# Complex-power feature generation, rotary attention, squared-ReLU MLP and routed experts

A Trainium2 kernel in raw Bass, and a series of changes to it. Each change is traced through the code, then its result is given.

The kernel first generates `h_feat` in `GROUPS` = 16 groups: dve builds complex factors in `low`, `high` and `gain`, act copies them with sign changes into the `hi` partitions and the `second` columns, dve multiplies them into `prod`, pe contracts `prod` into the two `misc` PSUM tensors, and act copies the result out. Every engine then runs `steps`, a software pipeline over `CH` = 16 slices of 256 tokens, in which a step works on several neighbouring slices at once. Pe fills the two `misc` tensors in turn with transposes and projections, while act and dve empty them and raise `taken`. Attention uses queries and keys split into bf16 parts, a row maximum taken by dve from a first score pass, and exponentials taken by act from a second pass. Semaphores order the engines, with most of the pipeline's waits written as counts per slice, and tokens that are routed get a final expert loop.

## The inputs

The reference program's inputs, by name, type and shape:

~~~text
x: float32 [16, 256, 64, 2]
L0_tok_log_dt: float32 [256]
L0_tok_inv_A_real: float32 [256, 64]
L0_tok_A_imag: float32 [256, 64]
L0_tok_B_ri: float32 [256, 64, 2]
L0_attn_Wq: float32 [256, 256]
L0_attn_bq: float32 [256]
L0_attn_Wk: float32 [64, 256]
L0_attn_bk: float32 [64]
L0_attn_Wv: float32 [64, 256]
L0_attn_bv: float32 [64]
L0_attn_Wo: float32 [256, 256]
L0_attn_bo: float32 [256]
L0_ffn_Ws1: float32 [256, 128]
L0_ffn_Ws2: float32 [128, 256]
L0_ffn_W1: float32 [8, 256, 128]
L0_ffn_W2: float32 [8, 128, 256]
L0_ffn_Wr: float32 [256, 8]
~~~

## The kernel

This version passes the check below. Parts that the changes do not touch are left out, as marked.

~~~python
from contextlib import ExitStack
import numpy as np
import concourse.bass as bass
from concourse import mybir
F32 = mybir.dt.float32
BF16 = mybir.dt.bfloat16
I32 = mybir.dt.int32
ACT = mybir.ActivationFunctionType
ALU = mybir.AluOpType
AX = mybir.AxisListType
P = 128
CH, SEQ, NS = 16, 256, 64
D = 256
TT = SEQ // P
A_N, B_N = 4, 64
NH, NKV, HD = 16, 4, 16
GQ = NH // NKV
QK_COLS = (NH + NKV) * HD
QKV = QK_COLS + NKV * HD
COL = 32
STACK = 6 * HD
KROWS = STACK + 3
UNITS = NH // 2
SCALE = 1.0 / float(np.sqrt(HD))
EPS = 1e-5
FF = 128
NE = 8
GH = 8
GROUPS = P // GH
GC = 2 * GH * B_N
class Batch:
    def __init__(self, base, half, shift):
        self.n = base + shift if isinstance(base, int) else base + shift
        self.static = isinstance(base, int)
        self.parity = shift % 2 if not self.static else self.n % 2
        self.half = half + shift // 2 if not self.static else self.n // 2
        self.back = lambda k: Batch(base, half, shift - k)
    @property
    def real(self):
        return not self.static or 0 <= self.n < CH
    def index(self):
        return slice(self.n, self.n + 1) if self.static else bass.ds(self.n, 1)
def steps(eng, step):
    for s in range(-3, 2):
        step(Batch(s, None, 0))
    with eng.Fori(1, CH // 2 - 2) as i:
        for par in range(2):
            step(Batch(2 * i, i, par))
    for s in range(CH - 4, CH + 1):
        step(Batch(s, None, 0))
def vit_block_kernel(nc, xh, log_dt, pole, wqkv, bqkv, wo, bo, ws1, ws2, w1, w2, wr,
                     cos_t, sin_t, ident_d, out):
    with ExitStack() as ctx:
        def sb(name, shape, dt=F32):
            return ctx.enter_context(nc.sbuf_tensor(name, shape, dt))
        def sem(name):
            return ctx.enter_context(nc.semaphore(name))
# ... lines 58 to 61 left out
        x2_keep = nc.dram_tensor("x2_keep", [CH, P, 2 * SEQ], F32, kind="Internal").ap()
# ... lines 63 to 97 left out
        HH = SEQ // 2
        def family(m, at, src, width=SEQ):
            return src[:, at:at + 2 * width * m].rearrange("p (m r h) -> p m r h", m=m, r=2)
# ... lines 101 to 136 left out
        max_ps = ctx.enter_context(nc.psum_tensor("max_ps", [P, 2, 512], F32))
        exp_ps = ctx.enter_context(nc.psum_tensor("exp_ps", [P, 2, 512], F32))
        ctx_ps = [ctx.enter_context(nc.psum_tensor(f"ctx_ps{i}", [P, 512], F32)) for i in range(2)]
        misc = [ctx.enter_context(nc.psum_tensor(f"misc{i}", [P, 512], F32)) for i in range(2)]
# ... lines 141 to 153 left out
        FILLS = list(shift_of)
# ... lines 155 to 179 left out
        def settle(eng):
            eng.wait_ge(ld_id, 16)
        def stacks(t):
            def heads(lo, n):
                return rope_sum[:, t, HD * lo:HD * (lo + n)].rearrange("p (n o d) -> p n o d", n=n, o=1)
            return (q_parts[:, t].rearrange("p n (k d) -> p n k d", k=6),
                    k_parts[:, t, :, 0:STACK].rearrange("p n (k d) -> p n k d", k=6),
                    heads(0, NH), heads(NH, NKV))
        def if_routed(eng):
            eng.wait_ge(counted, 1)
            rows = eng.value_load(routed_n[0:1, 0:1], min_val=0, max_val=P)
            return eng.If(rows > 0)
        def before(name, s):
            at = FILLS.index(name)
            for k in range(2, 2 * len(FILLS) + 1, 2):
                i = at - k
                other = FILLS[i % len(FILLS)]
                b = s.back(-(i // len(FILLS)) - shift_of[other])
                if b.real:
                    return other, b
            return None, None
        @block.sync
        def _(sp):
            for half in range(2):
                sp.dma_start(par_sb[NS * half:NS * (half + 1), 0, :],
                             log_dt[half:half + 1].to_broadcast([NS, HH])).then_inc(ld_dt, 16)
            sp.dma_start(par_sb[:, 1:5, :], pole).then_inc(ld_par, 16)
            sp.dma_start(ca, xh.rearrange("r n c h -> (r n) c h")).then_inc(ld_c, 16)
# ... lines 208 to 210 left out
            sp.dma_start(wqkv_sb[:], wqkv.rearrange("(k p) n -> p k n", p=P)).then_inc(ld_w, 16)
            sp.dma_start(wo_sb[:], wo.rearrange("(k p) n -> p k n", p=P)).then_inc(ld_w, 16)
            sp.dma_start(ws1_sb[:], ws1.rearrange("(k p) n -> p k n", p=P)).then_inc(ld_w, 16)
            sp.dma_start(ws2_sb[:], ws2).then_inc(ld_w, 16)
            sp.dma_start(wr_sb[:], wr.rearrange("(k p) n -> p k n", p=P)).then_inc(ld_w, 16)
            sp.dma_start(bqkv_sb[:], bqkv.to_broadcast([P, QKV])).then_inc(ld_w, 16)
            sp.dma_start(bo_sb[:], bo.to_broadcast([P, D])).then_inc(ld_w, 16)
            sp.dma_start(cos_sb[:], cos_t.rearrange("(t p) d -> p t d", p=P)).then_inc(ld_w, 16)
            sp.dma_start(sin_sb[:], sin_t.rearrange("(t p) d -> p t d", p=P)).then_inc(ld_w, 16)
            def load_slice(b):
                if b.static and b.n < 2:
                    sp.wait_ge(gen_ev, GROUPS)
                else:
                    sp.wait_ge(filled["t1"], b.n - 1)
                sp.dma_start(h_slice[b.parity][:], h_feat[:, b.index()].rearrange("p c a t -> p (c a) t")) \
                    .then_inc(sliced[b.parity], 16)
            def step(s):
# ... lines 228 to 232 left out
                if b.real:
                    sp.wait_ge(taken["t6"], b.n + 1)
                    sp.dma_start(x2_keep[b.index()].rearrange("c p f -> p (c f)"),
                                 x2_t[b.parity][:].rearrange("p k t -> p (k t)")).then_inc(kept[b.parity], 16)
                    sp.wait_ge(taken["down"], b.n + 1)
                    sp.dma_start(out[b.index()].rearrange("c (t p) f -> p (c t) f", p=P),
                                 h_all[:, b.index()].rearrange("p c t f -> p (c t) f")) \
                        .then_inc(stored[b.parity], 16)
                if c1.real:
                    sp.wait_ge(mparted, c1.n + 1)
                    sp.wait_ge(copied[c1.parity], 48 * (c1.half + 1))
                    for k in range(3):
                        sp.dma_start(q_exp[c1.parity][STACK + k:STACK + k + 1], max_parts[c1.parity][:, k, :]) \
                            .then_inc(max_row[c1.parity], 16)
            steps(sp, step)
            sp.wait_ge(stored[0], 16 * CH // 2)
            sp.wait_ge(stored[1], 16 * CH // 2)
            sp.wait_ge(kept[0], 16 * CH // 2)
            sp.wait_ge(kept[1], 16 * CH // 2)
            with if_routed(sp):
                with sp.Fori(0, NE) as e:
                    sp.wait_ge(ex_add, e * CH + 1)
                    sp.dma_start(w1_e, w1[bass.ds(e, 1)].rearrange("e (k p) f -> p (e k) f", p=P)).then_inc(ex_w, 16)
                    sp.dma_start(w2_e, w2[bass.ds(e, 1)].rearrange("e f d -> f (e d)")).then_inc(ex_w, 16)
                    with sp.Fori(0, CH) as c:
                        sp.wait_ge(ex_add, e * CH + c + 1)
                        sp.dma_start(x2_e.rearrange("p k t -> p (k t)"),
                                     x2_keep[bass.ds(c, 1)].rearrange("c p f -> p (c f)")).then_inc(ex_x, 16)
                sp.wait_ge(ex_add, NE * CH + 1)
                sp.dma_start(out.rearrange("c (t p) f -> p (c t) f", p=P),
                             h_all[:].rearrange("p c t f -> p (c t) f")).then_inc(ex_out, 16)
                sp.wait_ge(ex_out, 16)
        @block.tensor
        def _(pe):
            def generate(half):
                r, l1, l2 = (prod[half][k].rearrange("p (h t m) -> p h t m", h=GH, t=2) for k in (0, 2, 3))
                for h in range(GH):
                    for n, l in enumerate((l1, l2)):
                        for t in range(2):
                            last = pe.matmul(misc[half][64 * t:64 * t + 64, 64 * h:64 * h + 64],
                                             r[:, h, t, :], l[:, h, t, :], start=(n == 0), stop=(n == 1))
                last.then_inc(gen_mm, 1)
            def group(g, half):
                pe.wait_ge(multiplied, 4 * g + 4)
                pe.wait_ge(summed, g + 1)
                if not (isinstance(g, int) and g < 2):
                    pe.wait_ge(gen_ev, g - 1)
                generate(half)
            for g in range(2):
                group(g, g)
            with pe.Fori(1, GROUPS // 2) as i:
                for half in range(2):
                    group(2 * i + half, half)
            pe.wait_ge(ld_id, 16)
            pe.wait_ge(ident_cast, 1)
            pe.wait_ge(ld_w, 16 * 9)
            pe.wait_ge(gen_ev, GROUPS)
            def bank(name, s):
                other, b = before(name, s)
                if other:
                    pe.wait_ge(taken[other], b.n + 1)
                return misc[FILLS.index(name) % 2]
            def transpose_tiles(dst, src):
                for t in range(TT):
                    for k in range(2):
                        last = pe.transpose(dst[:, 256 * k + P * t:256 * k + P * (t + 1)],
                                            src[:, t, P * k:P * (k + 1)], ident[:])
                return last
            def heads_of(u):
                return [(j * GQ + u // 2, j, i) for i, j in enumerate((2 * (u % 2), 2 * (u % 2) + 1))]
            def max_scores(b, u):
                if not b.real:
                    return
                if u == 0:
                    for name in ("q00", "q01", "q10", "q11", "k01"):
                        pe.wait_ge(taken[name], b.n + 1)
                if not (b.static and b.n == 0 and u == 0):
                    pe.wait_ge(max_red, UNITS * b.n + u)
                for n, j, i in heads_of(u):
                    for t in range(TT):
                        last = pe.matmul(max_ps[:, i, SEQ * t:SEQ * (t + 1)],
                                         q_max[b.parity][0:STACK, n, P * t:P * (t + 1)],
                                         k_max[b.parity][0:STACK, j, :], start=True, stop=True)
                last.then_inc(max_mm, 1)
            def exp_scores(s, u):
                if not s.real:
                    return
                if u == 0:
                    pe.wait_ge(copied[s.parity], 48 * (s.half + 1))
                    pe.wait_ge(max_row[s.parity], 48 * (s.half + 1))
                if not (s.static and s.n == 0 and u == 0):
                    pe.wait_ge(exp_done, UNITS * s.n + u)
                for n, j, i in heads_of(u):
                    for t in range(TT):
                        last = pe.matmul(exp_ps[:, i, SEQ * t:SEQ * (t + 1)],
                                         k_exp[s.parity][0:KROWS, j, P * t:P * (t + 1)],
                                         q_exp[s.parity][0:KROWS, n, :], start=True, stop=True)
                last.then_inc(exp_mm, 1)
            def values(b, g):
                if not b.real:
                    return
                pe.wait_ge(exp_done, UNITS * b.n + 2 * g + 2)
                if g % 2 == 0 and not (b.static and b.n == 0):
                    pe.wait_ge(ctx_out[g // 2], b.n)
                for t in range(TT):
                    for j in range(NKV):
                        last = pe.matmul(ctx_ps[g // 2][COL * j:COL * (j + 1), SEQ * (g % 2):SEQ * (g % 2 + 1)],
                                         v_exp[b.parity][:, t, j, :], probs[g % 2][:, j, SEQ * t:SEQ * (t + 1)],
                                         start=(t == 0), stop=(t == TT - 1))
                last.then_inc(pv_mm, 1)
            def fill(name, s):
# ... lines 344 to 395 left out
                elif name == "t6":
                    pe.wait_ge(xn2_done, b.n + 1)
                    last = transpose_tiles(dst, xn2)
                elif name == "up":
                    pe.wait_ge(taken["t6"], b.n + 1)
                    for k in range(2):
                        last = pe.matmul(dst[:, 0:SEQ], ws1_sb[:, k, :], x2_t[b.parity][:, k, :],
# ... lines 403 to 408 left out
                elif name == "router":
                    for t in range(TT):
                        for k in range(2):
                            last = pe.matmul(dst[:, NE * t:NE * (t + 1)], x2_t[b.parity][:, k, P * t:P * (t + 1)],
                                             wr_sb[:, k, :], start=(k == 0), stop=(k == 1))
                last.then_inc(filled[name], 1)
            def step(s):
                near, far = s.back(-1), s.back(-2)
                values(s.back(1), 3)
                max_scores(near, 2)
                exp_scores(s, 0)
                fill("t4a", s)
                fill("t4b", s)
                max_scores(near, 3)
                exp_scores(s, 1)
                fill("t5", s)
                max_scores(near, 4)
                values(s, 0)
                exp_scores(s, 2)
                fill("wo", s)
                max_scores(near, 5)
                exp_scores(s, 3)
                fill("q00", s)
# ... lines 432 to 455 left out
            pe.wait_ge(gated, 1)
            pe.wait_ge(taken["down"], CH)
            pe.wait_ge(taken["router"], CH)
            pe.wait_ge(taken["up"], CH)
# ... lines 460 to 479 left out
        def _(act):
            act.wait_ge(ld_par, 16)
            act.activation(par_sb[:, 1, :], par_sb[:, 1, :], ACT.Exp).then_inc(exp_par, 1)
            lo, hi = slice(0, NS), slice(NS, P)
            first, second = slice(0, HH), slice(HH, SEQ)
            act.wait_ge(firsts, 4)
            act.wait_ge(families, 1)
            act.copy(low[hi, 1:8, :, second], low[hi, 1:8, :, first]).then_inc(spread, 1)
            act.wait_ge(spread, 1)
            act.copy(low[hi, 1:8, :, first], low[lo, 1:8, :, first]).then_inc(spread, 1)
            act.wait_ge(families, 2)
            act.copy(high[hi, :, 0, second], high[hi, :, 1, first]).then_inc(spread, 1)
            act.mul(high[hi, :, 1, second], high[hi, :, 0, first], -1.0).then_inc(spread, 1)
            act.wait_ge(spread, 4)
            act.copy(high[hi, :, 0, first], high[lo, :, 1, first]).then_inc(spread, 1)
            act.mul(high[hi, :, 1, first], high[lo, :, 0, first], -1.0).then_inc(spread, 1)
            act.wait_ge(families, 3)
            act.mul(gain[hi, :, 0, second], gain[hi, :, 0, first], -1.0).then_inc(spread, 1)
            act.copy(gain[hi, :, 1, second], gain[hi, :, 1, first]).then_inc(spread, 1)
            act.wait_ge(spread, 8)
            act.mul(gain[hi, :, 0, first], gain[lo, :, 0, first], -1.0).then_inc(spread, 1)
            act.copy(gain[hi, :, 1, first], gain[lo, :, 1, first]).then_inc(spread, 1)
            act.wait_ge(spread, 10)
            act.copy(low[lo, 1:8, :, second], low[hi, 1:8, :, second]).then_inc(spread, 1)
            act.mul(high[lo, :, 0, second], high[hi, :, 1, second], -1.0).then_inc(spread, 1)
            act.copy(high[lo, :, 1, second], high[hi, :, 0, second]).then_inc(spread, 1)
            act.mul(gain[lo, :, 0, second], gain[hi, :, 0, second], -1.0).then_inc(spread, 1)
            act.copy(gain[lo, :, 1, second], gain[hi, :, 1, second]).then_inc(spread, 1)
            def group(g, half):
                act.wait_ge(gen_mm, g + 1)
                dst = h_feat[:, :, :, g * GH:(g + 1) * GH] if isinstance(g, int) else \
                    h_feat[:, :, :, bass.ds(g * GH, GH)]
                act.copy(dst.rearrange("p c a h -> p h (c a)"),
                         misc[half][:].rearrange("p (h m) -> p h m", h=GH)).then_inc(gen_ev, 1)
            with act.Fori(0, GROUPS // 2) as i:
                for half in range(2):
                    group(2 * i + half, half)
            def take(name, s):
                b = s.back(-shift_of[name])
                if not b.real:
                    return
                src = misc[FILLS.index(name) % 2]
                act.wait_ge(filled[name], b.n + 1)
                if name == "t1":
                    act.copy(h_all[:, b.index()].rearrange("p c t f -> p (c t f)"), src[:]) \
                        .then_inc(taken[name], 1)
                elif name == "t2":
                    if not (b.static and b.n == 0):
                        act.wait_ge(filled["qkv1"], b.n)
                    act.copy(x_t[:].rearrange("p k t -> p (k t)"), src[:]).then_inc(taken[name], 1)
                elif name in ("q00", "q01", "q10", "q11"):
                    t, half = int(name[1]), int(name[2])
                    if name == "q00" and not (b.static and b.n < 2):
                        act.wait_ge(copied[b.parity], 48 * b.half)
                        act.wait_ge(max_mm, UNITS * (b.n - 1))
                    act.copy(q_max[b.parity][0:STACK, NH // 2 * half:NH // 2 * (half + 1), P * t:P * (t + 1)],
                             src[:].bitcast(BF16)[0:STACK].rearrange("p (n t) -> p n t", t=P)) \
                        .then_inc(taken[name], 1)
                elif name == "k01":
                    act.copy(k_max[b.parity][0:KROWS].rearrange("p j t -> p (j t)"),
                             src[:].bitcast(BF16)[0:KROWS]).then_inc(taken[name], 1)
                elif name == "t5":
                    if not (b.static and b.n == 0):
                        act.wait_ge(filled["wo"], b.n)
                    act.copy(ctx_t[:].rearrange("p k t -> p (k t)"), src[:]).then_inc(taken[name], 1)
                elif name == "t6":
                    if not (b.static and b.n < 2):
                        act.wait_ge(filled["router"], b.n - 1)
                        act.wait_ge(kept[b.parity], 16 * b.half)
                    act.copy(x2_t[b.parity][:].rearrange("p k t -> p (k t)"), src[:]).then_inc(taken[name], 1)
                elif name == "up":
                    if not (b.static and b.n == 0):
                        act.wait_ge(squared, b.n)
                    act.activation(hid_relu[:], src[:, 0:SEQ], ACT.Relu).then_inc(taken[name], 1)
            def exponentials(s, u):
                if not s.real:
                    return
                act.wait_ge(exp_mm, UNITS * s.n + u + 1)
                g, half = u // 2, u % 2
                if half == 0 and not (s.static and 4 * s.n + g < 2):
                    act.wait_ge(pv_mm, 4 * s.n + g - 1)
                act.activation(probs[g % 2][:, 2 * half:2 * half + 2, :], exp_ps[:], ACT.Exp, scale=SCALE) \
                    .then_inc(exp_done, 1)
            def move_operands(b):
                if not b.real:
                    return
                for name in ("q00", "q01", "q10", "q11", "k01", "qkv1"):
                    act.wait_ge(taken[name], b.n + 1)
                if not (b.static and b.n < 2):
                    act.wait_ge(pv_mm, 4 * (b.n - 1))
                act.dma_start(q_exp[b.parity][0:STACK], q_max[b.parity][0:STACK]).then_inc(copied[b.parity], 16)
                act.dma_start(k_exp[b.parity][0:KROWS], k_max[b.parity][0:KROWS]).then_inc(copied[b.parity], 16)
                act.dma_start(v_exp[b.parity][:], v_max[b.parity][:]).then_inc(copied[b.parity], 16)
            def cast_first(b, t):
                if not b.real:
                    return
                act.wait_ge(roped, 2 * b.n + t + 1)
                if not (b.static and b.n == 0):
                    act.wait_ge(filled[f"q{t}1"], b.n)
                    act.wait_ge(filled["k01"], b.n)
                qs, ks, q, k = stacks(t)
                wide = lambda m, n: m.to_broadcast([P, m.shape[1], n, HD])
                act.copy(qs[:, :, 0:3], wide(q, 3)).then_inc(cast, 1)
                act.copy(ks[:, :, 0:4:3], wide(k, 2)).then_inc(cast, 1)
                act.copy(ks[:, :, 5:6], k).then_inc(cast, 1)
            def step(s):
                late = s.back(-2)
# ... lines 587 to 615 left out
        def _(pool):
# ... lines 617 to 631 left out
            pool.tensor_copy(ident_b[:], ident[:]).then_inc(ident_cast, 1)
            def inverse_std(b, k, ag, ve, rs, used):
                pool.wait_ge(ag, 2 * b.n + 2)
                if not (b.static and b.n == 0):
                    pool.wait_ge(used, b.n)
                pool.tensor_tensor(var_eps[k][:], mean_var[k][:, :, 1], eps_tile[:], ALU.add).then_inc(ve, 1)
                pool.wait_ge(ve, b.n + 1)
                pool.tensor_tensor(rstd[k][:], var_eps[k][:], eps_pow[:], ALU.pow).then_inc(rs, 1)
            def rope(b, t):
                pool.wait_ge(taken[f"qkv{t}"], b.n + 1)
                if not (b.static and b.n == 0):
                    pool.wait_ge(parted, 4 * b.n)
                x = qkv[:, t, 0:QK_COLS]
                heads = x.rearrange("p (h d) -> p h d", d=HD)
                pairs = x.rearrange("p (h d r) -> p h d r", d=HD // 2, r=2)
                rc = rope_c[:, t].rearrange("p (h d) -> p h d", d=HD)
                rs_ = rope_s[:, t].rearrange("p (h d) -> p h d", d=HD)
                n = NH + NKV
                half = HD // 2
                def table(tab, lo, hi):
                    return tab[:, t:t + 1, lo:hi].to_broadcast([P, n, hi - lo])
                pool.tensor_tensor(rc, heads, table(cos_sb, 0, HD), ALU.mult).then_inc(rope_m, 1)
                pool.tensor_tensor(rs_[:, :, 0:half], pairs[:, :, :, 1], table(sin_sb, 0, half), ALU.mult) \
                    .then_inc(rope_m, 1)
                pool.tensor_tensor(rs_[:, :, half:HD], pairs[:, :, :, 0], table(sin_sb, half, HD), ALU.mult) \
                    .then_inc(rope_m, 1)
                pool.wait_ge(rope_m, 3 * (2 * b.n + t) + 3)
                pool.tensor_tensor(rope_sum[:, t], rope_c[:, t], rope_s[:, t], ALU.add).then_inc(roped, 1)
            def split(b, t):
                pool.wait_ge(cast, 3 * (2 * b.n + t) + 3)
                qs, ks, q, k = stacks(t)
                rest_q = rope_c[:, t, 0:NH * HD].rearrange("p (n o d) -> p n o d", n=NH, o=1)
                rest_k = rope_c[:, t, NH * HD:QK_COLS].rearrange("p (n o d) -> p n o d", n=NKV, o=1)
                wide = lambda m: m.to_broadcast([P, m.shape[1], 2, HD])
                pool.tensor_tensor(qs[:, :, 3:5], wide(q), wide(qs[:, :, 0:1]), ALU.subtract).then_inc(part_m, 1)
                pool.tensor_tensor(ks[:, :, 1:5:3], wide(k), wide(ks[:, :, 0:1]), ALU.subtract) \
                    .then_inc(part_m, 1)
                pool.tensor_tensor(rest_q, q, qs[:, :, 0:1], ALU.subtract).then_inc(part_m, 1)
                pool.tensor_tensor(rest_k, k, ks[:, :, 0:1], ALU.subtract).then_inc(part_m, 1)
                pool.wait_ge(part_m, 4 * (2 * b.n + t) + 4)
                pool.tensor_tensor(ks[:, :, 2:3], rest_k, ks[:, :, 1:2], ALU.subtract).then_inc(parted, 1)
                pool.tensor_tensor(qs[:, :, 5:6], rest_q, qs[:, :, 3:4], ALU.subtract).then_inc(parted, 1)
            def split_max(b):
                pool.wait_ge(taken["mt"], b.n + 1)
                if not (b.static and b.n < 2):
                    pool.wait_ge(max_row[b.parity], 48 * b.half)
                m = max_parts[b.parity]
                pool.tensor_tensor(m[:, 0, :], neg_max_t[:], zeros[:], ALU.add).then_inc(mpart_m, 1)
                pool.wait_ge(mpart_m, 3 * b.n + 1)
                pool.tensor_tensor(max_rest[:], neg_max_t[:], m[:, 0, :], ALU.subtract).then_inc(mpart_m, 1)
                pool.wait_ge(mpart_m, 3 * b.n + 2)
                pool.tensor_tensor(m[:, 1, :], max_rest[:], zeros[:], ALU.add).then_inc(mpart_m, 1)
                pool.wait_ge(mpart_m, 3 * b.n + 3)
                pool.tensor_tensor(m[:, 2, :], max_rest[:], m[:, 1, :], ALU.subtract).then_inc(mparted, 1)
            def step(s):
                post, late, pre, scored = s.back(1), s.back(-2), s.back(-3), s.back(-1)
# ... lines 688 to 699 left out
                if pre.real:
                    pool.wait_ge(xn_done, pre.n + 1)
                    h = h_all[:, pre.index()].rearrange("p c t f -> p (c t) f")
                    pool.tensor_tensor(h, h, bo_sb[:].rearrange("p (o f) -> p o f", o=1).to_broadcast([P, TT, D]),
                                       ALU.add).then_inc(bias_in, 1)
            steps(pool, step)
        @block.vector
        def _(dve):
            links = [0]
            def put(ins):
                links[0] += 1
                ins.then_inc(chain, 1)
                return links[0]
            def link(ins):
                dve.wait_ge(chain, put(ins))
            first = slice(0, HH)
# ... lines 716 to 747 left out
            link(dve.scalar_tensor_tensor(out=low[:, 1, 1, first], in0=b_, scalar=2.0, in1=one_a,
                                          op0=ALU.mult, op1=ALU.mult))
            def square(dst, z):
                put(dve.tensor_tensor(tmp_sq, z, z, ALU.mult))
                done = put(dve.scalar_tensor_tensor(out=dst[:, 1, :], in0=z[:, 0, :], scalar=2.0, in1=z[:, 1, :],
                                                    op0=ALU.mult, op1=ALU.mult))
                dve.wait_ge(chain, done - 1)
                return put(dve.tensor_tensor(dst[:, 0, :], tmp_sq[:, 0, :], tmp_sq[:, 1, :], ALU.subtract))
            def product(dst, many, one):
                m = many.shape[1]
                shape = [P, m, 2, HH]
                re = one[:, 0:1, :].rearrange("p (m r) h -> p m r h", m=1).to_broadcast(shape)
                im = one[:, 1:2, :].rearrange("p (m r) h -> p m r h", m=1).to_broadcast(shape)
                put(dve.tensor_tensor(tmp_re[:, 0:m], many, re, ALU.mult))
                link(dve.tensor_tensor(tmp_im[:, 0:m], many, im, ALU.mult))
                put(dve.tensor_tensor(dst[:, :, 0, :], tmp_re[:, 0:m, 0, :], tmp_im[:, 0:m, 1, :], ALU.subtract))
                return put(dve.tensor_tensor(dst[:, :, 1, :], tmp_re[:, 0:m, 1, :], tmp_im[:, 0:m, 0, :], ALU.add))
            there = lambda count: dve.wait_ge(chain, count)
            lw, hg, gn = (fam[:, :, :, first] for fam in (low, high, gain))
            there(square(lw[:, 2], lw[:, 1]))
            w4_at = square(lw[:, 4], lw[:, 2])
            w3_at = product(lw[:, 3:4], lw[:, 1:2], lw[:, 2])
            there(w4_at)
            w8_at = square(hg[:, 1], lw[:, 4])
            there(w3_at)
            low_at = product(lw[:, 5:8], lw[:, 1:4], lw[:, 4])
            there(w8_at)
            w16_at = square(hg[:, 2], hg[:, 1])
            there(low_at)
            dve.engine_nop().then_inc(families, 1)
            put(dve.tensor_scalar(gn[:, 0, 0, :], br_p, 2.0, None, ALU.mult))
            put(dve.tensor_scalar(gn[:, 0, 1, :], bi_p, -2.0, None, ALU.mult))
            there(w16_at)
            w32_at = square(hg[:, 4], hg[:, 2])
            w24_at = product(hg[:, 3:4], hg[:, 1:2], hg[:, 2])
            there(w32_at)
            w64_at = square(w64, hg[:, 4])
            there(w24_at)
            high_at = product(hg[:, 5:8], hg[:, 1:4], hg[:, 4])
            there(w64_at)
            link(dve.tensor_scalar(w64[:, 1, :], w64[:, 1, :], -1.0, None, ALU.mult))
            dve.engine_nop().then_inc(families, 1)
            w128_at = square(w128, w64)
            gain1_at = product(gn[:, 1:2], gn[:, 0:1], w64)
            there(w128_at)
            there(gain1_at)
            there(product(gn[:, 2:4], gn[:, 0:2], w128))
            dve.engine_nop().then_inc(families, 1)
            dve.wait_ge(ld_c, 16 * 3)
            dve.wait_ge(firsts, 4)
            dve.wait_ge(spread, 6)
            def group(g, half):
                if not (isinstance(g, int) and g < 2):
                    dve.wait_ge(gen_mm, g - 1)
                hs = slice(g * 2 * GH, (g + 1) * 2 * GH) if isinstance(g, int) else bass.ds(g * 2 * GH, 2 * GH)
                n = 2 * GH
                for r in range(2):
                    xs = high[:, :, r, hs].rearrange("p (m o) h -> p h m o", o=1).to_broadcast([P, n, 8, 8])
                    ys = low[:, :, r, hs].rearrange("p (o m) h -> p h o m", o=1).to_broadcast([P, n, 8, 8])
                    dve.tensor_tensor(prod[half][r].rearrange("p (h i j) -> p h i j", h=n, i=8), xs, ys,
                                      ALU.mult).then_inc(multiplied, 1)
                if isinstance(g, int) and g == 0:
                    dve.wait_ge(spread, 10)
                for r, c in enumerate((ca, cb)):
                    xs = c[:, :, hs].rearrange("p (c o) h -> p h c o", o=1).to_broadcast([P, n, CH, A_N])
                    ys = gain[:, :, r, hs].rearrange("p (o m) h -> p h o m", o=1).to_broadcast([P, n, CH, A_N])
                    dve.tensor_tensor(prod[half][2 + r].rearrange("p (h c a) -> p h c a", h=n, c=CH), xs, ys,
                                      ALU.mult).then_inc(multiplied, 1)
                dve.wait_ge(multiplied, 4 * g + 2)
                dve.tensor_tensor(prod[half][0], prod[half][0], prod[half][1], ALU.subtract).then_inc(summed, 1)
            for g in range(2):
                group(g, g)
            dve.wait_ge(spread, 15)
            with dve.Fori(1, GROUPS // 2) as i:
                for half in range(2):
                    group(2 * i + half, half)
            dve.wait_ge(ld_w, 16 * 9)
            dve.wait_ge(consts, 8)
            def statistics(b, k, src, st, ag):
                for t in range(TT):
                    dve.bn_stats(stats[k][:, t, :], src[:, t, :]).then_inc(st, 1)
                dve.wait_ge(st, 2 * b.n + 2)
                if not (b.static and b.n == 0):
                    dve.wait_ge([xn_done, xn2_done][k], b.n)
                dve.memset(carrier[:], 0.0)
                for t in range(TT):
                    dve.bn_aggr(mean_var[k][:, t, :], stats[k][:, t, :]).then_inc(ag, 1)
            def normalize(b, k, dst, src, rs, done):
                dve.wait_ge(rs, b.n + 1)
                for t in range(TT):
                    last = dve.tensor_scalar(dst[:, t, :], src[:, t, :], mean_var[k][:, t, 0:1],
                                             rstd[k][:, t:t + 1], ALU.subtract, ALU.mult)
                last.then_inc(done, 1)
            def tokens_of(b):
                return h_all[:, b.index()].rearrange("p c t f -> p (c t) f")
            def row_max(b, u):
                if not b.real:
                    return
                g, half = u // 2, u % 2
                dve.wait_ge(max_mm, UNITS * b.n + u + 1)
                if u == 0 and not (b.static and b.n == 0):
                    dve.wait_ge(filled["mt"], b.n)
                dve.tensor_reduce(neg_max[:, :, 2 * half:2 * half + 2, g].rearrange("p t j -> p j t"),
                                  max_ps[:].rearrange("p j (t k) -> p j t k", t=TT), AX.X, ALU.max,
                                  negate=True).then_inc(max_red, 1)
            def take_ctx(b, half):
                if not b.real:
                    return
                dve.wait_ge(pv_mm, 4 * b.n + 2 * half + 2)
                if not (b.static and b.n == 0):
                    dve.wait_ge(filled["t4b"], b.n)
                dve.tensor_copy(ctx_raw[:, 2 * half:2 * half + 2, :].rearrange("p g t -> p (g t)"),
                                ctx_ps[half][:]).then_inc(ctx_out[half], 1)
            def take(name, s):
                b = s.back(-shift_of[name])
                if not b.real:
                    return
                src = misc[FILLS.index(name) % 2]
                dve.wait_ge(filled[name], b.n + 1)
                if name in ("down", "wo"):
                    if name == "wo":
                        dve.wait_ge(bias_in, b.n + 1)
                    h = tokens_of(b)
                    dve.tensor_tensor(h, src[:].rearrange("p (t f) -> p t f", t=TT), h, ALU.add) \
                        .then_inc(taken[name], 1)
                elif name in ("t4a", "t4b"):
                    t = int(name == "t4b")
                    heads = src[:].rearrange("p (g j d) -> p g j d", g=GQ, j=NKV)
                    if not (b.static and b.n == 0):
                        dve.wait_ge(filled["t5"], b.n)
                    dve.reciprocal(ctx_sum[:, t], heads[:, :, :, HD]).then_inc(sumd, 1)
                    dve.wait_ge(sumd, 2 * b.n + t + 1)
                    inv = ctx_sum[:, t].rearrange("p g (j o) -> p g j o", o=1).to_broadcast([P, GQ, NKV, HD])
                    dve.tensor_tensor(ctx_n[:, t].rearrange("p j g d -> p g j d"), heads[:, :, :, 0:HD], inv,
                                      ALU.mult).then_inc(taken[name], 1)
                elif name in ("qkv0", "qkv1"):
                    t = int(name[-1])
                    if not (b.static and b.n == 0):
                        dve.wait_ge(rope_m, 6 * b.n)
                    if not (b.static and b.n < 2):
                        dve.wait_ge(copied[b.parity], 48 * b.half)
                    dve.tensor_tensor(qkv[:, t, 0:QK_COLS], src[:, 0:QK_COLS], bqkv_sb[:, 0:QK_COLS], ALU.add)
                    dve.tensor_tensor(v_max[b.parity][:, t, :, 0:HD],
                                      src[:, QK_COLS:QKV].rearrange("p (j d) -> p j d", j=NKV),
                                      bqkv_sb[:, QK_COLS:QKV].rearrange("p (j d) -> p j d", j=NKV),
                                      ALU.add).then_inc(taken[name], 1)
                elif name == "router":
                    dve.tensor_copy(logits[:, b.index(), :].rearrange("p c e -> p (c e)"), src[:, 0:TT * NE]) \
                        .then_inc(taken[name], 1)
                elif name == "mt":
                    if not (b.static and b.n == 0):
                        dve.wait_ge(mparted, b.n)
                    dve.tensor_copy(neg_max_t[:], src[0:NH, 0:SEQ]).then_inc(taken[name], 1)
            def square(b):
                if not b.real:
                    return
                dve.wait_ge(taken["up"], b.n + 1)
                if not (b.static and b.n == 0):
                    dve.wait_ge(filled["down"], b.n)
                dve.tensor_tensor(hid[:], hid_relu[:], hid_relu[:], ALU.mult).then_inc(squared, 1)
            def step(s):
                near, far, pre, post = s.back(-1), s.back(-2), s.back(-3), s.back(1)
                take_ctx(post, 1)
                row_max(near, 2)
                take("t4a", s)
                take("t4b", s)
                row_max(near, 3)
                row_max(near, 4)
                take("wo", s)
                if post.real:
                    settle(dve)
                    dve.wait_ge(taken["wo"], post.n + 1)
                    statistics(post, 1, tokens_of(post), st2, ag2)
                row_max(near, 5)
                if pre.real:
                    settle(dve)
                    dve.wait_ge(taken["t1"], pre.n + 1)
                    statistics(pre, 0, tokens_of(pre), st1, ag1)
                if post.real:
                    if not (post.static and post.n == 0):
                        dve.wait_ge(filled["t6"], post.n)
                    normalize(post, 1, xn2, tokens_of(post), rs2, xn2_done)
                take_ctx(s, 0)
                row_max(near, 6)
                if pre.real:
                    if not (pre.static and pre.n == 0):
                        dve.wait_ge(filled["t2"], pre.n)
                    normalize(pre, 0, xn, tokens_of(pre), rs1, xn_done)
                row_max(near, 7)
                square(post)
                take("mt", s)
                row_max(far, 0)
                take("down", s)
                take("router", s)
                row_max(far, 1)
                take("qkv0", s)
                take("qkv1", s)
            steps(dve, step)
            lg = logits[:].rearrange("p c (t e) -> p (c t) e", e=NE)
            per_tile = lambda m: m.rearrange("p (t o) -> p t o", o=1).to_broadcast([P, tiles, NE])
            dve.wait_ge(taken["router"], CH)
            dve.wait_ge(filled["mt"], CH)
            dve.wait_ge(filled["down"], CH)
            link(dve.tensor_reduce(top1, lg, AX.X, ALU.max))
            link(dve.tensor_tensor(is_top, lg, per_tile(top1), ALU.is_equal))
# ... lines 953 to 956 left out
            link(dve.tensor_scalar(n_top, n_top, 1.0, None, ALU.is_equal))
            dve.tensor_tensor(top2, top2, top1, ALU.subtract).then_inc(gaps, 1)
            dve.wait_ge(gap_exp, 1)
            link(dve.tensor_scalar(exp_gap, exp_gap, 1.0, None, ALU.add))
# ... lines 961 to 967 left out
            with if_routed(dve):
                for i in range(2):
                    dve.wait_ge(stored[i], 16 * CH // 2)
                dve.memset(carrier[:], 0.0).then_inc(ex_add, 1)
                with dve.Fori(0, NE) as e:
# ... lines 973 to 984 left out
def kernel(**inputs):
# ... lines 986 to 989 left out
    def pair_order(a):
        return a.reshape(*a.shape[:-1], 2, 128).swapaxes(-1, -2).reshape(a.shape)
# ... lines 992 to 1018 left out
    for name, a in arrays.items():
        a = _np.ascontiguousarray(a)
        names[f"in_{name}"] = a
        args.append(nc.dram_tensor(f"in_{name}", a.shape, _mybir.dt.from_np(a.dtype), kind="ExternalInput").ap())
    out = nc.dram_tensor("out_0", (CH, SEQ, D), _mybir.dt.float32, kind="ExternalOutput").ap()
# ... lines 1024 to 1027 left out
~~~

## The check

Each version is built for the chip and then run in the instruction-level simulator with its race detector on. The run must end, and the outputs must be finite and agree with the reference within bounds. A version can fail by a data race (a PSUM bank conflict among them), a semaphore race, a deadlock, NaN or inf, wrong values, a read of memory that it has not written, or a refusal by the build. The simulator fills memory that was never written with NaN and refuses most reads of bytes that still belong to an earlier tile.

## Change 1, to the kernel above

~~~diff
--- before.py
+++ after.py
@@ -496,7 +496,6 @@
             act.wait_ge(families, 3)
             act.mul(gain[hi, :, 0, second], gain[hi, :, 0, first], -1.0).then_inc(spread, 1)
             act.copy(gain[hi, :, 1, second], gain[hi, :, 1, first]).then_inc(spread, 1)
-            act.wait_ge(spread, 8)
             act.mul(gain[hi, :, 0, first], gain[lo, :, 0, first], -1.0).then_inc(spread, 1)
             act.copy(gain[hi, :, 1, first], gain[lo, :, 1, first]).then_inc(spread, 1)
             act.wait_ge(spread, 10)
~~~

This change removes act's wait for spread to reach 8, which stood between the two instructions that fill gain[hi, ..., second] and the two that overwrite gain[hi, ..., first]. Two things are to be checked: whether each write to gain[hi, ..., first] is ordered behind the earlier read of the same bytes, and whether every remaining wait on spread still implies the writes its consumer reads.

After `act.wait_ge(families, 3)`, `act.mul(gain[hi, :, 0, second], gain[hi, :, 0, first], -1.0)` reads plane 0 and carries the seventh increment of `spread`; the copy of plane 1 carries the eighth. The next instruction, `act.mul(gain[hi, :, 0, first], gain[lo, :, 0, first], -1.0)`, writes exactly the bytes that the seventh read. The last wait on `spread` before it is now `act.wait_ge(spread, 4)`, which covers two `low` and two `high` instructions. `families` is raised by dve before act reads `gain`, so it says nothing about act's reads.

The Trainium skill's page on activation LUTs states that back-to-back ACTIVATEs overlap, so queue position does not show that the read has ended. The write is unordered against it, and plane 1 repeats the fault one instruction later.

Fifteen increments remain. Ten precede `act.wait_ge(spread, 10)`, so 10 still implies all ten, and 15 implies all. `dve.wait_ge(spread, 6)` stands as it did. Those waits hold, but none of them stands between that read and the overwrite, which leaves a data race on `gain`.

Verdict: it fails with a data race.

Result: the version failed with a data race.

~~~text
RaceCondition: Single-core race (core 0)
WRITE(arena) without proper synchronization with prior op READ(arena) which is Activation instruction #8, but this WRITE is only synchronized with Activation instructions through #5.
Prior Instruction I-2559 : ACT Activation wait:S[families]>=3 out=[dt.float32@arena_set+778368:[[12032, 64], [512, 4], [1, 128]]] in=[dt.float32@arena_set+778240:[[12032, 64], [512, 4], [1, 128]], 0, -1, 0] func=ActivationFunctionType.Identity  update:S[spread]++1
Current Instruction I-2561 : ACT Activation out=[dt.float32@arena_set+778240:[[12032, 64], [512, 4], [1, 128]]] in=[dt.float32@arena_set+8192:[[12032, 64], [512, 4], [1, 128]], 0, -1, 0] func=ActivationFunctionType.Identity  update:S[spread]++1
~~~

## Change 2, to the kernel above

~~~diff
--- before.py
+++ after.py
@@ -490,7 +490,6 @@
             act.wait_ge(families, 2)
             act.copy(high[hi, :, 0, second], high[hi, :, 1, first]).then_inc(spread, 1)
             act.mul(high[hi, :, 1, second], high[hi, :, 0, first], -1.0).then_inc(spread, 1)
-            act.wait_ge(spread, 4)
             act.copy(high[hi, :, 0, first], high[lo, :, 1, first]).then_inc(spread, 1)
             act.mul(high[hi, :, 1, first], high[lo, :, 0, first], -1.0).then_inc(spread, 1)
             act.wait_ge(families, 3)
~~~

This change removes act's wait for spread to reach 4, which stood between the two instructions that fill high[hi, ..., second] and the two that overwrite high[hi, ..., first]. Two things are to be checked: whether the remaining waits on families and spread cover every value of high that is read later, and whether each overwrite of high[hi, ..., first] is ordered behind the read of those bytes.

Dve raises `families` to 2 after `link(dve.tensor_scalar(w64[:, 1, :], w64[:, 1, :], -1.0, None, ALU.mult))`, whose chain count lies past `high_at`, so the `first` columns of `high` are complete when act reads them. Act reads `high[hi, ..., second]` only behind `act.wait_ge(spread, 10)`, which exactly ten increments precede. Dve reads `high` behind `spread` 6 for groups 0 and 1, whose columns 0 to 31 lie in `first`, and behind 15 for the rest. The values read later are covered.

`act.mul(high[hi, :, 1, second], high[hi, :, 0, first], -1.0)` reads plane 0 and carries the fourth increment. Directly behind it, `act.copy(high[hi, :, 0, first], high[lo, :, 1, first])` writes plane 0. The last wait on `spread` that act has passed is `act.wait_ge(spread, 1)`, which covers only the first `low` copy, and `families` counts dve's work alone.

Nothing says that the fourth instruction has finished reading when the copy writes. The overwrite of plane 1 has the same fault against the third instruction, but plane 0 is written first, so the race is met there.

Verdict: it fails with a data race.

Result: the version failed with a data race.

~~~text
RaceCondition: Single-core race (core 0)
WRITE(arena) without proper synchronization with prior op READ(arena) which is Activation instruction #5, but this WRITE is only synchronized with Activation instructions through #2.
Prior Instruction I-2554 : ACT Activation out=[dt.float32@arena_set+774528:[[12032, 64], [512, 8], [1, 128]]] in=[dt.float32@arena_set+774144:[[12032, 64], [512, 8], [1, 128]], 0, -1, 0] func=ActivationFunctionType.Identity  update:S[spread]++1
Current Instruction I-2555 : ACT TensorCopy out=[dt.float32@arena_set+774144:[[12032, 64], [512, 8], [1, 128]]] in=[dt.float32@arena_set+4352:[[12032, 64], [512, 8], [1, 128]]]  update:S[spread]++1
~~~

## Change 3, to the kernel above

~~~diff
--- before.py
+++ after.py
@@ -28,6 +28,7 @@
 GH = 8
 GROUPS = P // GH
 GC = 2 * GH * B_N
+SUMMED = 4
 class Batch:
     def __init__(self, base, half, shift):
         self.n = base + shift if isinstance(base, int) else base + shift
@@ -264,20 +265,23 @@
                 sp.wait_ge(ex_out, 16)
         @block.tensor
         def _(pe):
-            def generate(half):
-                r, l1, l2 = (prod[half][k].rearrange("p (h t m) -> p h t m", h=GH, t=2) for k in (0, 2, 3))
-                for h in range(GH):
-                    for n, l in enumerate((l1, l2)):
+            def generate(g, half):
+                r1, r2, l1, l2 = (prod[half][k].rearrange("p (h t m) -> p h t m", h=GH, t=2) for k in range(4))
+                for h in reversed(range(GH)):
+                    if h == SUMMED - 1:
+                        pe.wait_ge(summed, g + 1)
+                    pairs = [(r1, l1), (r1, l2)] + [(r2, l1), (r2, l2)] * (h >= SUMMED)
+                    for n, (r, l) in enumerate(pairs):
                         for t in range(2):
                             last = pe.matmul(misc[half][64 * t:64 * t + 64, 64 * h:64 * h + 64],
-                                             r[:, h, t, :], l[:, h, t, :], start=(n == 0), stop=(n == 1))
+                                             r[:, h, t, :], l[:, h, t, :], start=(n == 0),
+                                             stop=(n == len(pairs) - 1))
                 last.then_inc(gen_mm, 1)
             def group(g, half):
                 pe.wait_ge(multiplied, 4 * g + 4)
-                pe.wait_ge(summed, g + 1)
                 if not (isinstance(g, int) and g < 2):
                     pe.wait_ge(gen_ev, g - 1)
-                generate(half)
+                generate(g, half)
             for g in range(2):
                 group(g, g)
             with pe.Fori(1, GROUPS // 2) as i:
@@ -488,11 +492,11 @@
             act.wait_ge(spread, 1)
             act.copy(low[hi, 1:8, :, first], low[lo, 1:8, :, first]).then_inc(spread, 1)
             act.wait_ge(families, 2)
-            act.copy(high[hi, :, 0, second], high[hi, :, 1, first]).then_inc(spread, 1)
-            act.mul(high[hi, :, 1, second], high[hi, :, 0, first], -1.0).then_inc(spread, 1)
+            act.mul(high[hi, :, 0, second], high[hi, :, 1, first], -1.0).then_inc(spread, 1)
+            act.copy(high[hi, :, 1, second], high[hi, :, 0, first]).then_inc(spread, 1)
             act.wait_ge(spread, 4)
-            act.copy(high[hi, :, 0, first], high[lo, :, 1, first]).then_inc(spread, 1)
-            act.mul(high[hi, :, 1, first], high[lo, :, 0, first], -1.0).then_inc(spread, 1)
+            act.mul(high[hi, :, 0, first], high[lo, :, 1, first], -1.0).then_inc(spread, 1)
+            act.copy(high[hi, :, 1, first], high[lo, :, 0, first]).then_inc(spread, 1)
             act.wait_ge(families, 3)
             act.mul(gain[hi, :, 0, second], gain[hi, :, 0, first], -1.0).then_inc(spread, 1)
             act.copy(gain[hi, :, 1, second], gain[hi, :, 1, first]).then_inc(spread, 1)
@@ -501,8 +505,8 @@
             act.copy(gain[hi, :, 1, first], gain[lo, :, 1, first]).then_inc(spread, 1)
             act.wait_ge(spread, 10)
             act.copy(low[lo, 1:8, :, second], low[hi, 1:8, :, second]).then_inc(spread, 1)
-            act.mul(high[lo, :, 0, second], high[hi, :, 1, second], -1.0).then_inc(spread, 1)
-            act.copy(high[lo, :, 1, second], high[hi, :, 0, second]).then_inc(spread, 1)
+            act.copy(high[lo, :, 0, second], high[hi, :, 1, second]).then_inc(spread, 1)
+            act.mul(high[lo, :, 1, second], high[hi, :, 0, second], -1.0).then_inc(spread, 1)
             act.mul(gain[lo, :, 0, second], gain[hi, :, 0, second], -1.0).then_inc(spread, 1)
             act.copy(gain[lo, :, 1, second], gain[hi, :, 1, second]).then_inc(spread, 1)
             def group(g, half):
@@ -772,6 +776,7 @@
             there(w3_at)
             low_at = product(lw[:, 5:8], lw[:, 1:4], lw[:, 4])
             there(w8_at)
+            link(dve.tensor_scalar(hg[:, 1, 1, :], hg[:, 1, 1, :], -1.0, None, ALU.mult))
             w16_at = square(hg[:, 2], hg[:, 1])
             there(low_at)
             dve.engine_nop().then_inc(families, 1)
@@ -785,7 +790,6 @@
             there(w24_at)
             high_at = product(hg[:, 5:8], hg[:, 1:4], hg[:, 4])
             there(w64_at)
-            link(dve.tensor_scalar(w64[:, 1, :], w64[:, 1, :], -1.0, None, ALU.mult))
             dve.engine_nop().then_inc(families, 1)
             w128_at = square(w128, w64)
             gain1_at = product(gn[:, 1:2], gn[:, 0:1], w64)
@@ -814,7 +818,9 @@
                     dve.tensor_tensor(prod[half][2 + r].rearrange("p (h c a) -> p h c a", h=n, c=CH), xs, ys,
                                       ALU.mult).then_inc(multiplied, 1)
                 dve.wait_ge(multiplied, 4 * g + 2)
-                dve.tensor_tensor(prod[half][0], prod[half][0], prod[half][1], ALU.subtract).then_inc(summed, 1)
+                part = slice(0, GC // GH * SUMMED)
+                dve.tensor_tensor(prod[half][0][:, part], prod[half][0][:, part], prod[half][1][:, part],
+                                  ALU.add).then_inc(summed, 1)
             for g in range(2):
                 group(g, g)
             dve.wait_ge(spread, 15)
~~~

This change conjugates the powers in high from hg[:, 1] on, adjusts signs to match, and splits the product sum between a half-width vector add and extra matmuls. Two things are to be checked: whether high[:, 5:8] is complete when families reaches 2 releases act, and whether signs and the SUMMED split give each column of misc both products exactly once.

`high_at` is the count of the second of two writes into `hg[:, 5:8]`, and `there(w64_at)` awaits an older count. The `link` on `w64` is gone, so `dve.engine_nop().then_inc(families, 1)` orders act. It reaches the engine and is queued behind both writes; by the skill's PSUM page VectorE's queue is strict FIFO and an update attached to an engine instruction fires when that instruction completes. The passing kernel already rests on this order in `normalize`, where `last.then_inc(done, 1)` answers for the earlier tile too. Hence `families` 2 follows both. `tmp_re` is next written in `gain1_at`, behind `dve.wait_ge(chain, done - 1)`, a count past `high_at`.

Write a power as a+ib and `low` as c+id. The `lo` planes now hold a and -b, and adding the products gives ac-bd. Act gives `hi` the planes b and a, so the sum is bc+ad. The former subtraction gave the same pair. `w64` inherits the conjugate.

Each `h` has 128 columns, so `part` is 0:512, `h` 0 to 3. Pe awaits `summed` at `h` = 3 and uses `r1` there; `h` 4 to 7 use raw `r1` and `r2` against `l1` and `l2`, columns the add never writes. Each product enters once.

Verdict: it passes the check.

Result: the version passed the check.
